# A change to a kernel

A Trainium2 kernel in raw Bass. Each change is traced through the code before it is run; then its result is given, and at the end why.

## The kernel

This version passes the check below. Parts that the changes do not touch are left out, as marked.

~~~python
from contextlib import ExitStack
import concourse.bass as bass
from concourse import mybir
F32 = mybir.dt.float32
BF16 = mybir.dt.bfloat16
ACT = mybir.ActivationFunctionType
ALU = mybir.AluOpType
AX = mybir.AxisListType
P = 128
T = 512
NT = T // P
H = 16
HD = P // H
DM = 64
NC2 = H * DM // P
E = 8
EPS = 1e-5
MASKED = -1e30
G4 = 4
NG = H // G4
# ... lines 21 to 27 left out
ROWS4 = 3 * G4
JOBS4 = ROWS4 * NG
LEAD = 16
BELOW = HD + 1
LAYERS = ["attn_a", "moe_1", "attn_b", "moe_2", "lin_attn", "adapter_1", "rel_attn", "adapter_2"]
def build(nc, a_x, a_wq, a_wk, a_wv, a_wo, b_wattn, b_wout, m_ws, m_bs, m_wg, m_wu, m_wd,
          l_wk, l_wv, l_wq, l_wbeta, l_wout, r_wq, r_wk, r_wv, r_wp, r_bp, r_rel,
          d_gate, d_dw, d_db, d_uw, d_ub, out):
    B = a_x.shape[0]
    F = m_wg.shape[2]
    FT = [(j * P, min(P, F - j * P)) for j in range((F + P - 1) // P)]
    NF = len(FT)
    BN = d_dw.shape[1]
    KD = E * BN // P
    assert (a_x.shape[1], a_x.shape[2]) == (T, P) and r_rel.shape[0] == 2 * P and 2 * BN == P
    with ExitStack() as ctx:
        def sb(name, shape, dt=F32):
            return ctx.enter_context(nc.sbuf_tensor(name, shape, dt))
        def sem(name):
            return ctx.enter_context(nc.semaphore(name))
        ident = sb("ident", [P, P])
# ... lines 49 to 54 stand in the diff
        k_one = sb("k_one", [P, 1])
        spaced_q = [sb(f"spaced_q_{n}", [P, H * BELOW + 24]) for n in "abr"]
        padded_k = [sb(f"padded_k_{n}", [P, H, 32]) for n in "abr"]
        w_a = sb("w_a", [P, 2, P])
        w_b = sb("w_b", [P, 2, P])
        w_r = sb("w_r", [P, 3, P])
        relT = sb("relT", [P, 2, 3 * P], BF16)
        ws = sb("ws", [P, E])
# ... lines 63 to 70 stand in the diff
        wbeta = sb("wbeta", [P, H])
        wout_l = sb("wout_l", [P, NC2, P])
        gateT = sb("gateT", [P, E])
        downT = sb("downT", [P, KD, P])
        upT = sb("upT", [P, KD, P])
        down_b = sb("down_b", [P, KD])
        up_b = sb("up_b", [E, P])
        x = sb("x", [P, NT, P])
        x_next = sb("x_next", [P, NT, P])
        stats = sb("stats", [P, NT, 6])
        moments = sb("moments", [P, NT, 2])
        rstd = sb("rstd", [P, NT])
        xn = sb("xn", [P, NT, P])
        xnT = sb("xnT", [P, T])
        val_row = sb("values", [P, NT, H * BELOW + 24])
        values = val_row[:, :, 0:H * BELOW].rearrange("p t (h d) -> p t h d", h=H)
        WORK = 31400
        work = sb("work", [P, WORK])
        def part(at, shape, dt=F32):
# ... lines 90 to 93 left out
            assert at + words <= WORK, (at + words, WORK)
# ... lines 95 to 114 left out
        q_diag, q_end = part(r_at, [2, H, T], BF16)
        q_parts, at = part(q_end, [2, T + 2], BF16)
# ... lines 117 to 128 left out
        lg, at = part(at, [NT, E])
# ... lines 130 to 153 left out
        d_hid, at = part(at, [KD, T])
        d_up, at = part(at, [KD, P])
# ... lines 156 to 162 left out
        d_w, at = part(at, [E])
        d_s, at = part(at, [1])
        d_w4, at = part(at, [KD])
        d_wT, at = part(at, [P])
        psum = ctx.enter_context(nc.psum_tensor("banks", [P, 8, 512], F32))
        def bank(n):
            return psum[:, n, :]
# ... lines 170 to 173 left out
        zeroed = sem("zeroed")
# ... lines 175 to 187 left out
        xnT_ok = sem("norm_columns")
# ... lines 189 to 201 left out
        a_cols = sem("attn_group_columns")
        a_rows = sem("attn_group_rows")
        a_o = sem("attn_heads_out")
        a_oT = sem("attn_out_transposed")
# ... lines 206 to 217 stand in the diff
        r_diag = sem("rel_diagonals")
        r_a = sem("rel_qk_products")
        r_rows_in = sem("rel_qk_rows")
        r_b = sem("rel_shifted_rows")
# ... lines 222 to 224 left out
        r_pTa = sem("rel_prob_columns_act")
        r_pTv = sem("rel_prob_columns_vec")
# ... lines 227 to 269 left out
        d_exs = sem("ad_exp")
        d_dn = sem("ad_down_products")
        d_hs = sem("ad_hidden")
        d_ws = sem("ad_mix")
# ... lines 274 to 290 stand in the diff
            (stage[:, 6, :], r_wv), (stage[:, 7, :], r_wp),
            (stage[:, 8:10, :], r_rel.rearrange("(j p) d -> p j d", p=P)),
            (stage[:, 10:10 + KD, :], d_dw.rearrange("e c d -> (e c) d").rearrange("(j p) d -> p j d", p=P)),
# ... lines 294 to 300 stand in the diff
            (wg[:, :, :], m_wg.rearrange("e d f -> d e f")), (wu[:, :, :], m_wu.rearrange("e d f -> d e f")),
        ] + [(wd[0:n, :, j, :], m_wd[:, f0:f0 + n, :].rearrange("e f d -> f e d")) for j, (f0, n) in enumerate(FT)]
        lin_loads = [
            (wk_l[:, :], l_wk), (wv_l[:, :], l_wv), (wq_l[:, :], l_wq), (wbeta[:, :], l_wbeta),
# ... lines 305 to 307 left out
        def _(sp):
            with nc.allow_non_contiguous_dma(reason="biases by partition"):
                for dst, src in loads:
                    sp.dma_start(dst, src).then_inc(loaded, 16)
            sp.dma_start(x_next[:, :, :], x_rows[0]).then_inc(x_in, 16)
            for dst, src in expert_loads:
                sp.dma_start(dst, src).then_inc(experts_in, 16)
            for dst, src in lin_loads:
                sp.dma_start(dst, src).then_inc(lin_in, 16)
            sp.nop().then_inc(x_free, 1)
            def turn(b, last):
# ... lines 319 to 329 stand in the diff
                sp.sem_clear(turn_sems)
                sp.nop().then_inc(started, 1)
                sp.wait_ge(x_out, 16 * b + 16)
                if not last:
                    sp.nop().then_inc(x_free, 1)
            with sp.Fori(0, B - 1) as b:
                turn(b, False)
            turn(B - 1, True)
        def column_head(c):
            return (c + 2) % G4
        def pad_bank(i):
            return 3 + i % 4
        def pool_norm(eng, n):
            for t, done in ((0, 8), (2, 12)):
                eng.wait_ge(normed, 12 * n + done)
                eng.tensor_tensor(rstd[:, t:t + 2], rstd[:, t:t + 2], half[:, 0:1].to_broadcast([P, 2]),
                                  ALU.pow).then_inc(rstd_ok, 1)
        def pool_attn(eng, n):
            for c in range(JOBS4):
                G, hh, j = c // ROWS4, column_head(c), c % ROWS4 // G4
                eng.wait_ge(s_exp, JOBS4 * n + c + 1)
                v = prob4[:, G % 2, hh, C_COL[j]:C_COL[j] + P]
                if j == 2:
                    v = bass.AP(v.tensor, v.offset, [list(v.ap[0]), [C_COL[3] - C_COL[2], 2], [1, P]])
# ... lines 354 to 356 left out
        def pool_rel(eng):
            for c in range(P // IC):
                eng.wait_ge(r_even, IC // 8 * (c + 1))
                for b in (0, 4, 7, 8):
                    v = sc[:, :, b, IC * c:IC * c + IC]
                    eng.affine_select(out=v, in_=v, compare_op=ALU.is_ge, fill=MASKED, base=IC * c,
                                      pattern=[[0, H], [1, IC]],
                                      channel_multiplier=-1).then_inc(r_diag, 1)
        def pool_lin(eng):
            eng.wait_ge(xnT_ok, 5)
            eng.memset(l_st[:, :, :, :], 0.0).then_inc(l_zero, 1)
            for i in range(NC2):
# ... lines 369 to 373 left out
                eng.tensor_tensor(l_sqk[:, i % 2, :], k, k, ALU.mult).then_inc(l_sqks, 1)
            eng.wait_ge(l_bok, 1)
            for c in range(NC2 + 2):
                if c < NC2:
                    eng.wait_ge(l_vks, c + 1)
                    v = l_v[:, :, P * c:P * c + P].rearrange("p t (r d) -> p t r d", r=2)
                    eng.tensor_tensor(v, v, l_beta[:, :, 2 * c:2 * c + 2].unsqueeze(3)
                                      .to_broadcast([P, NT, 2, DM]), ALU.mult).then_inc(l_bv, 1)
                if c >= 2:
# ... lines 383 to 385 left out
                    eng.tensor_tensor(v, v, l_tmp[:, c % 2, :, :], ALU.add).then_inc(l_os, 1)
        @block.gpsimd
        def _(eng):
# ... lines 389 to 400 stand in the diff
                              pattern=[[1, P]], channel_multiplier=-1).then_inc(const, 1)
            eng.affine_select(out=keep_ge[:, :], in_=keep_ge[:, :], compare_op=ALU.is_ge, fill=0.0, base=0,
                              pattern=[[-1, P]], channel_multiplier=1).then_inc(const, 1)
            eng.affine_select(out=before[:, :, :], in_=before[:, :, :], compare_op=ALU.is_gt, fill=0.0, base=0,
                              pattern=[[1, E], [-1, E]], channel_multiplier=0).then_inc(const, 1)
            n_const = 4
            v = mask_row[:, T - P:T]
# ... lines 408 to 410 left out
            for hh in range(G4):
                eng.wait_ge(const, n_const)
                eng.affine_select(out=k_one[:, :], in_=k_one[:, :], compare_op=ALU.not_equal, fill=1.0,
# ... lines 414 to 420 stand in the diff
                eng.wait_ge(const, n_const)
                eng.affine_select(out=tab[:, :], in_=tab[:, :], compare_op=ALU.is_gt, fill=0.0, base=width,
                                  pattern=[[width, n]], channel_multiplier=-1).then_inc(const, 1)
                n_const += 1
            assert n_const == CONSTS
            with eng.Fori(0, B) as b:
# ... lines 427 to 430 left out
                pool_norm(eng, 2)
                pool_attn(eng, 1)
                pool_norm(eng, 3)
# ... lines 434 to 441 stand in the diff
                eng.nop().then_inc(ended, 1)
                eng.wait_ge(started, b + 1)
        def act_norm(eng, n):
            half_T = T // 2
            for i in range(2):
                eng.wait_ge(xn_T, 2 * n + i + 1)
                cols = slice(half_T * i, half_T * i + half_T)
                m = eng.activation(xnT[:, cols], bank(6 + i)[:, cols], ACT.Copy)
            m.then_inc(xnT_ok, 1)
        def group_columns(eng, n, G, bk):
# ... lines 452 to 454 left out
            eng.activation(xnT[:, :], bank(bk), ACT.Copy).then_inc(a_cols, 1)
        def act_attn(eng, n, scale):
            for i in range(2 * NG):
                eng.wait_ge(p_qk, 2 * NG * n + i + 1)
                if i % 2 == 0:
                    m = eng.activation(q4[:, i // 2, :], bank(pad_bank(i)), ACT.Copy, scale=scale)
                else:
                    m = eng.activation(k4[:, i // 2, :], bank(pad_bank(i)), ACT.Identity, bias=k_one[:, 0:1])
                m.then_inc(p_st, 1)
            for c in range(JOBS4):
                G, hh, j = c // ROWS4, column_head(c), c % ROWS4 // G4
                if G >= 2 and c % ROWS4 == 0:
                    eng.wait_ge(s_pv, NG * n + G - 1)
                eng.wait_ge(s_col, JOBS4 * n + c + 1)
# ... lines 469 to 474 left out
            eng.activation(xnT[:, :], bank(0), ACT.Copy).then_inc(a_oTs, 1)
        def act_moe(eng, n):
            eng.wait_ge(m_lgd, n + 1)
            eng.activation(ex[:, :, :], lgd[:, :, :], ACT.Exp).then_inc(m_ex, 1)
            for i in range(E * NF):
                w = FT[i % NF][1]
                eng.wait_ge(m_g, E * NF * n + i + 1)
                if i >= 2:
                    eng.wait_ge(m_h, E * NF * n + i - 1)
                eng.activation(silu[0:w, i % 2, :], bank(i % 2)[0:w, :], ACT.Silu).then_inc(m_silu, 1)
        def act_lin(eng):
            eng.wait_ge(l_bz, 1)
            eng.activation(l_beta[:, :, :], bank(6)[:, 0:NT * H].rearrange("p (t h) -> p t h", t=NT),
                           ACT.Exp, scale=-1.0).then_inc(l_be, 1)
            def value_rows(i):
                eng.wait_ge(l_vp, i + 1)
                half, t = i // NT, i % NT
                eng.activation(l_v[:, t, 512 * half:512 * half + 512], bank(2 + i % 2), ACT.Copy).then_inc(l_vr, 1)
            for i in range(2 * NC2):
                dst = (l_qT, l_kT)[i % 2][:, i // 2, :]
                eng.wait_ge(l_pq, i + 1)
                eng.activation(dst, bank(i % 2), ACT.Copy).then_inc(l_qk, 1)
# ... lines 497 to 507 left out
            def columns(c):
                eng.wait_ge(l_oT, c + 1)
                eng.activation(l_kT[:, c, :], bank(6 + c % 2), ACT.Copy).then_inc(l_oTs, 1)
            for c in range(NC2):
# ... lines 512 to 516 left out
                for r in range(2):
                    own = slice(DM * r, DM * r + DM)
                    i = eng.activation(l_st[own, c % 2, :, own],
                                       bank(2 + c % 2)[own, 0:(NT - 1) * P].rearrange("p (u d) -> p u d", d=P)[:, :, own],
                                       ACT.Copy)
# ... lines 522 to 526 left out
        def act_adapter(eng, n):
            eng.wait_ge(d_lgs, n + 1)
            eng.activation(d_ex[:, :], d_lg[:, :], ACT.Exp, bias=d_negm[:, 0:1],
                           accum_out=d_z[:, 0:1]).then_inc(d_exs, 1)
            for k in range(KD):
# ... lines 532 to 542 stand in the diff
            else:
                eng.wait_ge(r_pTa, sum(not vector_copies(b) for b in range(a + 1)))
        def copy_columns(eng, copy, a):
            tiles, hh = row_tiles(a)
            h = G4 * (a // ROWS4) + hh
            eng.wait_ge(r_pT, a + 1)
            bk, col = bank(5 + a % 2), 0
            for t in tiles:
                for first, n in ([(0, 3), (3, 1)] if t == 3 else [(0, t + 1)]):
                    at = SLOT[(first, t)]
                    m = copy(sc[:, h, at:at + 3 * n - 2:3, :],
# ... lines 554 to 565 stand in the diff
                    m = eng.activation(r_cols(0, i // 2), bank(bk), ACT.Copy, scale=scale)
                else:
                    m = eng.activation(r_cols(1, i // 2), bank(bk), ACT.Identity, bias=k_one[:, 0:1])
                m.then_inc(p_st, 1)
            for i in range(4):
                columns_of(i, 4 + i)
            for i in range(P // 8):
                q8 = slice(8 * i, 8 * i + 8)
                eng.wait_ge(r_rel_ok, 2 * i + 2)
                v = bank((2 * i + 1) % 4).rearrange("p (i t h) -> p h t i", i=8, t=NT)
                eng.activation(sc[:, :, 1:10:4, q8], v[:, :, 1:4, :], ACT.Copy)
                eng.activation(sc[:, :, 3, q8], v[:, :, 3, :], ACT.Copy).then_inc(r_odd, 1)
                eng.wait_ge(r_even, i + 1)
                v = bank((2 * i) % 4).rearrange("p (i t h) -> p h t i", i=8, t=NT)
                eng.activation(sc[:, :, 2:7:4, q8], v[:, :, 2:4, :], ACT.Copy).then_inc(r_late, 1)
            def qk_rows_in(a):
# ... lines 582 to 584 left out
                N = C_N[a % ROWS4 // G4]
                eng.activation(r_rows[:, a % NROWS, 0:N], bank(a % 3)[:, 0:N], ACT.Copy).then_inc(r_rows_in, 1)
            def exps(a):
# ... lines 588 to 590 left out
                for n, t in enumerate(tiles):
                    v = r_rows[:, a % NROWS, col:col + (t + 1) * P]
                    m = eng.activation(v, v, ACT.Exp, scale=-1.0, bias=r_neg_max[:, a % NROWS, n:n + 1])
                    col += (t + 1) * P
                m.then_inc(r_p, 1)
            def copies(b):
                for a in range(BURST * b, BURST * b + BURST):
                    if not vector_copies(a):
                        copy_columns(eng, lambda out, in_: eng.activation(out, in_, ACT.Copy), a).then_inc(r_pTa, 1)
            for b in range(BURSTS + 2):
# ... lines 601 to 613 stand in the diff
            eng.wait_ge(a_oT, 3)
            eng.activation(xnT[:, :], bank(0), ACT.Copy).then_inc(a_oTs, 1)
        @block.scalar
        def _(eng):
            eng.wait_ge(weights, 6)
            with eng.Fori(0, B) as b:
                act_norm(eng, 0)
                act_attn(eng, 0, float(HD) ** -0.5)
# ... lines 622 to 637 left out
        def pe_norm(eng, n):
            for t in range(NT):
                eng.wait_ge(xn_ok, 4 * n + t + 1)
                m = eng.transpose(bank(6 + t // 2)[:, P * t:P * t + P], xn[:, t, :], ident[:, :])
                if t % 2 == 1:
                    m.then_inc(xn_T, 1)
        def group_rows(eng, n, G, bk):
            eng.wait_ge(a_cols, NG * n + G + 1)
# ... lines 646 to 652 stand in the diff
            m.then_inc(a_oT, 1)
# ... lines 654 to 660 stand in the diff
            def project(i):
                if i >= 4:
                    eng.wait_ge(p_st, 2 * NG * n + i - 3)
                for hh in range(G4):
                    h = G4 * (i // 2) + hh
                    w_h = padded_k[n][:, h, :] if i % 2 else spaced_q[n][:, BELOW * h:BELOW * h + 32]
                    m = eng.matmul(bank(pad_bank(i))[32 * hh:32 * hh + 32, :], w_h, xnT[:, :],
                                   start=True, stop=True)
                m.then_inc(p_qk, 1)
            def score_rows(k):
                G = k // ROWS4
                tiles, hh = row_tiles(k)
                if k % ROWS4 == 0:
                    eng.wait_ge(p_st, 2 * NG * n + 2 * G + 2)
                if k >= 3:
                    eng.wait_ge(s_max, JOBS4 * n + k - 2)
                own = slice(32 * hh, 32 * hh + 32)
                col = 0
                for t in tiles:
                    N = (t + 1) * P
                    m = eng.matmul(bank(k % 3)[:, col:col + N], q4[own, G, P * t:P * t + P], k4[own, G, 0:N],
# ... lines 682 to 684 left out
            def max_columns(G):
                eng.wait_ge(s_max, JOBS4 * n + ROWS4 * (G + 1))
# ... lines 687 to 694 left out
            def score_columns(c):
# ... lines 696 to 698 left out
                if c >= 3:
                    eng.wait_ge(s_exp, JOBS4 * n + c - 2)
                else:
                    eng.wait_ge(p_st, 2 * NG * (n + 1))
                own = slice(32 * hh, 32 * hh + 32)
# ... lines 704 to 710 left out
            def weigh_group(G, keys):
                last = min(keys[-1], 2)
                eng.wait_ge(s_keep, JOBS4 * n + ROWS4 * G + G4 * (last + 1))
# ... lines 714 to 722 left out
            eng.wait_ge(xnT_ok, 2 * n + 1)
            project(0)
            project(1)
            for t in range(NT):
                m = eng.matmul(bank(7)[:, P * t:P * t + P], xnT[:, P * t:P * t + P], w[:, 0, :],
# ... lines 728 to 734 left out
            for k in range(2 * NG + 1, JOBS4 + LEAD):
                if k < JOBS4:
                    score_rows(k)
                if k >= LEAD:
                    c = k - LEAD
                    G, at = c // ROWS4, c % ROWS4
# ... lines 741 to 746 left out
                        weigh_group(G - 1, [2, 3])
                    if G >= 1 and at == 9:
                        group_rows(eng, n, G - 1, 6 + (G - 1) % 2)
                if k % ROWS4 == 2 and ROWS4 <= k < JOBS4 + 3:
# ... lines 751 to 762 stand in the diff
                if e >= 2:
                    eng.wait_ge(m_acc, E * n + e - 1)
                for t in range(NT):
                    for j, (_, w) in enumerate(FT):
                        m = eng.matmul(bank(4 + e % 2)[:, P * t:P * t + P],
                                       hidden[0:w, e % 2, j, P * t:P * t + P], wd[0:w, e, j, :],
                                       start=(j == 0), stop=(j == NF - 1))
                m.then_inc(m_y, 1)
            for e in range(E):
                for j, (f0, w) in enumerate(FT):
                    i = NF * e + j
                    if i >= 2:
                        eng.wait_ge(m_silu, E * NF * n + i - 1)
                    eng.matmul(bank(i % 2)[0:w, :], wg[:, e, f0:f0 + w], xnT[:, :],
                               start=True, stop=True).then_inc(m_g, 1)
                    if i >= 2:
                        eng.wait_ge(m_h, E * NF * n + i - 1)
                    eng.matmul(bank(2 + i % 2)[0:w, :], wu[:, e, f0:f0 + w], xnT[:, :],
# ... lines 781 to 784 left out
        def pe_lin(eng):
            eng.wait_ge(lin_in, 16 * len(lin_loads))
            eng.wait_ge(xnT_ok, 5)
            for t in range(NT):
                m = eng.matmul(bank(6)[:, H * t:H * t + H], xnT[:, P * t:P * t + P], wbeta[:, :],
# ... lines 790 to 863 left out
            def transposes(c):
# ... lines 865 to 867 left out
                for t in range(NT):
                    m = eng.transpose(bank(6 + c % 2)[:, P * t:P * t + P], l_v[:, t, P * c:P * c + P], ident[:, :])
# ... lines 870 to 885 left out
        def pe_adapter(eng, n):
            eng.wait_ge(xnT_ok, (6, 8)[n])
            for k in range(KD):
                eng.matmul(bank(k), downT[:, k, :], xnT[:, :], start=True, stop=True).then_inc(d_dn, 1)
                if k == 0:
                    eng.wait_ge(d_pool, n + 1)
# ... lines 892 to 909 stand in the diff
                    h = G4 * (i // 2) + hh
                    w_h = padded_k[2][:, h, :] if i % 2 else spaced_q[2][:, BELOW * h:BELOW * h + 32]
                    m = eng.matmul(bank(bk)[32 * hh:32 * hh + 32, :], w_h, xnT[:, :], start=True, stop=True)
                m.then_inc(p_qk, 1)
            eng.wait_ge(xnT_ok, 7)
            eng.matmul(bank(0), w[:, 0, :], xnT[:, :], start=True, stop=True).then_inc(r_q_raw, 1)
            for t in range(NT):
# ... lines 917 to 925 stand in the diff
                    k = 2 * i + par
                    if i >= 2:
                        eng.wait_ge((r_even, r_odd)[par], i - 1)
                    if i >= 2 and par == 0:
                        eng.wait_ge(r_late, i - 1)
                    for q in range(8 * i, 8 * i + 8):
                        first = (P * par - q) % (2 * P)
                        out = bank(k % 4)[:, 64 * (q % 8):64 * (q % 8) + 64].rearrange("p (t h) -> p t h", t=NT)
                        for n, (rp, qp) in enumerate([(0, 0), (0, 1), (1, 0)]):
                            q_now = q_diag[:, qp, :, :].rearrange("p h (t i) -> p i t h", t=NT)[:, q]
# ... lines 936 to 938 left out
            def qk_rows(a):
                tiles, hh = row_tiles(a)
                G = a // ROWS4
                if a % ROWS4 == 0:
                    eng.wait_ge(p_st, 4 * NG + 2 * G + 2)
                own = slice(32 * hh, 32 * hh + 32)
                if a >= BURST:
                    eng.wait_ge(r_rows_in, a - BURST + 1)
                col = 0
                for t in tiles:
                    N = (t + 1) * P
                    m = eng.matmul(bank(a % 3)[:, col:col + N], r_cols(0, G)[own, P * t:P * t + P],
                                   r_cols(1, G)[own, 0:N], start=True, stop=True)
                    col += N
                m.then_inc(r_a, 1)
            def shifted_rows(a):
                tiles, hh = row_tiles(a)
                h = G4 * (a // ROWS4) + hh
# ... lines 957 to 959 left out
                for t in tiles:
                    for s in range(t + 1):
                        m = eng.transpose(bank(3 + a % 2)[:, col:col + P], sc[:, h, SLOT[(s, t)], :], ident[:, :])
                        col += P
                m.then_inc(r_b, 1)
            def columns(a):
# ... lines 966 to 968 left out
                    wait_copied(eng, a - 2)
                for col in range(0, P * sum(t + 1 for t in tiles), P):
                    m = eng.transpose(bank(5 + a % 2)[:, col:col + P], r_rows[:, a % NROWS, col:col + P],
# ... lines 972 to 978 stand in the diff
                for s in keys:
                    at = SLOT[(s, s)]
                    for hh in range(G4):
                        h = G4 * G + hh
                        m = eng.matmul(bank(7)[32 * hh:32 * hh + 32, P * s:T],
# ... lines 984 to 992 left out
            for b in range(BURSTS + 2):
                jobs = range(BURST * b, BURST * b + BURST)
                if b < BURSTS:
# ... lines 996 to 999 left out
                for a in jobs:
                    if b < BURSTS:
                        shifted_rows(a)
                    if b >= 2:
                        columns(a - 2 * BURST)
# ... lines 1005 to 1010 left out
                        eng.wait_ge(p_st, 6 * NG)
                    weigh_group(b // 4 - 1, range(NT))
                if b >= 7 and b % 4 == 3:
# ... lines 1014 to 1020 stand in the diff
            eng.wait_ge(const, CONSTS)
            for n in range(NSTAGE):
                m = eng.transpose(bank(n // 4)[:, P * (n % 4):P * (n % 4) + P], stage[:, n, :], ident[:, :])
                if n % 4 == 3 or n == NSTAGE - 1:
                    m.then_inc(stage_T, 1)
            eng.transpose(bank(6)[:, 0:E], stage_gate[0:E, :], ident[0:E, 0:E]).then_inc(stage_T, 1)
# ... lines 1027 to 1047 left out
        def _(eng):
            steps = [0]
            def link(ins):
                steps[0] += 1
                ins.then_inc(step, 1)
                eng.wait_ge(step, steps[0])
            def flat(n):
                return bank(n).rearrange("p (t d) -> p t d", t=NT)
            def norm(n, rest_of_x=None):
# ... lines 1057 to 1075 left out
                for t in range(NT):
                    eng.wait_ge(rstd_ok, 2 * n + t // 2 + 1)
                    eng.tensor_scalar(xn[:, t, :], src[:, t, :], moments[:, t, 0:1], rstd[:, t:t + 1],
                                      ALU.subtract, ALU.mult).then_inc(xn_ok, 1)
            def add_to_x(bk, done, n, src=x):
                def half(i):
                    eng.wait_ge(done, 2 * n + i + 1)
                    tiles = slice(2 * i, 2 * i + 2)
                    eng.tensor_tensor(x[:, tiles, :], src[:, tiles, :],
                                      bank(bk + i)[:, 0:2 * P].rearrange("p (t d) -> p t d", t=2),
                                      ALU.add).then_inc(x_done, 1)
# ... lines 1087 to 1091 left out
            def heads_out(n, G, bk, inv):
# ... lines 1093 to 1095 left out
                eng.tensor_tensor(
                    xn[:, :, HD * G4 * G:HD * G4 * (G + 1)].rearrange("p t (h d) -> p t h d", h=G4),
                    o[:, :, :, 0:HD], inv[:, G % 2, :, :].unsqueeze(3).to_broadcast([P, NT, G4, HD]),
                    ALU.mult).then_inc(a_o, 1)
            def attn(n):
# ... lines 1101 to 1103 left out
                def row_max(k):
                    G = k // ROWS4
                    tiles, hh = row_tiles(k)
                    eng.wait_ge(s_row, JOBS4 * n + k + 1)
                    if G >= 2:
                        eng.wait_ge(s_maxT, NG * n + G - 1)
                    if k >= 2:
                        eng.wait_ge(s_max, JOBS4 * n + k - 1)
                    col = 0
                    for t in tiles:
                        N = (t + 1) * P
                        m = eng.tensor_tensor_reduce(out=summed[:, k % 2, col:col + N], in0=bank(k % 3)[:, col:col + N],
                                                     in1=mask_row[:, T - N:T], scale=1.0, scalar=MASKED,
                                                     op0=ALU.add, op1=ALU.max,
                                                     accum_out=max_tile[:, G % 2, t, 32 * hh + HD:32 * hh + BELOW])
# ... lines 1119 to 1124 left out
                for k in range(JOBS4 + 3):
                    if k < JOBS4:
                        row_max(k)
                    for G in range(2):
                        if k == ROWS4 * (G + 1) + LEAD + 9:
                            heads_out(n, G, 6 + G, rden4)
                    if k % ROWS4 == 2 and k >= ROWS4:
                        shift_q(k // ROWS4 - 1)
                for G in range(2, NG):
                    heads_out(n, G, 6 + G % 2, rden4)
                if n == 0:
                    eng.wait_ge(x_free, 1)
# ... lines 1137 to 1144 stand in the diff
                mine = lg[:, :, :].unsqueeze(3).to_broadcast([P, NT, E, E])
                other = lg[:, :, :].unsqueeze(2).to_broadcast([P, NT, E, E])
                link(eng.tensor_tensor(eq[:, :, :, :], other, mine, ALU.is_equal))
                link(eng.tensor_tensor(eq[:, :, :, :], eq[:, :, :, :],
                                       before[:, :, :].unsqueeze(1).to_broadcast([P, NT, E, E]), ALU.mult))
                link(eng.tensor_tensor(gt[:, :, :, :], other, mine, ALU.is_gt))
                link(eng.tensor_tensor(gt[:, :, :, :], gt[:, :, :, :], eq[:, :, :, :], ALU.add))
                link(eng.tensor_reduce(rank[:, :, :], gt[:, :, :, :], AX.X, ALU.add))
                eng.wait_ge(m_ex, n + 1)
                link(eng.scalar_tensor_tensor(out=mix[:, :, :], in0=rank[:, :, :], scalar=2.0, in1=ex[:, :, :],
                                              op0=ALU.is_lt, op1=ALU.mult))
                link(eng.tensor_reduce(tot[:, :], mix[:, :, :], AX.X, ALU.add))
                link(eng.reciprocal(tot[:, :], tot[:, :]))
                eng.tensor_tensor(mix[:, :, :], mix[:, :, :], tot[:, :].unsqueeze(2).to_broadcast([P, NT, E]),
                                  ALU.mult).then_inc(m_mix, 1)
                def add(e):
# ... lines 1161 to 1165 left out
                    for t in range(NT):
                        i = eng.scalar_tensor_tensor(out=x[:, t, :], in0=bank(4 + e % 2)[:, P * t:P * t + P],
                                                     scalar=mix[:, t, e:e + 1], in1=x[:, t, :],
                                                     op0=ALU.mult, op1=ALU.add)
# ... lines 1170 to 1173 left out
                for e in range(E):
                    for j, (_, w) in enumerate(FT):
                        i = NF * e + j
                        eng.wait_ge(m_u, E * NF * n + i + 1)
                        eng.wait_ge(m_silu, E * NF * n + i + 1)
                        if e >= 2:
                            eng.wait_ge(m_y, E * n + e - 1)
                        eng.tensor_tensor(hidden[0:w, e % 2, j, :], silu[0:w, i % 2, :], bank(2 + i % 2)[0:w, :],
                                          ALU.mult).then_inc(m_h, 1)
# ... lines 1183 to 1185 left out
            def lin():
# ... lines 1187 to 1189 left out
                def reduce_keys(j):
                    half, t = j // NT, j % NT
                    eng.wait_ge(l_sqks, j + 1)
                    eng.tensor_reduce(l_ssum[:, 1, t, 8 * half:8 * half + 8],
                                      l_sqk[:, j % 2, :].rearrange("p (h d) -> p h d", d=DM), AX.X,
                                      ALU.add).then_inc(l_ssk, 1)
# ... lines 1196 to 1203 left out
                eng.tensor_copy(l_ssum[:, 0, :, :].rearrange("p t h -> p (t h)"),
                                bank(5)[:, 0:NT * H]).then_inc(l_ssc, 1)
# ... lines 1206 to 1216 left out
                def scale_values(c):
# ... lines 1218 to 1220 left out
                    eng.tensor_tensor(dst, src,
                                      l_inv[:, 1, :, 2 * c:2 * c + 2].unsqueeze(3).to_broadcast([P, NT, 2, DM]),
                                      ALU.mult).then_inc(l_vks, 1)
                def mask_scores(c):
                    for r in range(2):
# ... lines 1226 to 1229 left out
                        eng.tensor_tensor(l_wt[:, c % 2, r, :, :], flat(r),
                                          keep_ge[:, :].unsqueeze(1).to_broadcast([P, NT, P]),
                                          ALU.mult).then_inc(l_wts, 1)
                def sum_states(c):
# ... lines 1234 to 1236 left out
                    eng.tensor_tensor(s[0], s[0], s[1], ALU.add).then_inc(l_sums, 1)
                def scale_out(c):
# ... lines 1239 to 1243 left out
                    eng.tensor_tensor(dst, o,
                                      l_inv[:, 0, :, 2 * c:2 * c + 2].unsqueeze(3).to_broadcast([P, NT, 2, DM]),
                                      ALU.mult).then_inc(l_ts, 1)
# ... lines 1247 to 1257 left out
            def adapter(n):
                eng.wait_ge(xnT_ok, (6, 8)[n])
                link(eng.tensor_reduce(pooled[:, 0:1], xnT[:, :], AX.X, ALU.add))
                eng.tensor_scalar(pool_rep[:, :], pooled[:, 0:1].to_broadcast([P, P]), 1.0 / T, None,
                                  ALU.mult).then_inc(d_pool, 1)
                eng.wait_ge(d_gate_ok, n + 1)
                link(eng.tensor_copy(d_lg[:, :], bank(6)[:, 0:E]))
                eng.tensor_reduce(d_negm[:, 0:1], d_lg[:, :], AX.X, ALU.max, negate=True).then_inc(d_lgs, 1)
                mine = d_lg[:, :].unsqueeze(2).to_broadcast([P, E, E])
                other = d_lg[:, :].unsqueeze(1).to_broadcast([P, E, E])
                link(eng.tensor_tensor(d_eq[:, :, :], other, mine, ALU.is_equal))
                link(eng.tensor_tensor(d_eq[:, :, :], d_eq[:, :, :], before[:, :, :], ALU.mult))
                link(eng.tensor_tensor(d_gt[:, :, :], other, mine, ALU.is_gt))
                link(eng.tensor_tensor(d_gt[:, :, :], d_gt[:, :, :], d_eq[:, :, :], ALU.add))
                link(eng.tensor_reduce(d_rank[:, :], d_gt[:, :, :], AX.X, ALU.add))
                eng.wait_ge(d_exs, n + 1)
                link(eng.scalar_tensor_tensor(out=d_w[:, :], in0=d_rank[:, :], scalar=2.0, in1=d_ex[:, :],
                                              op0=ALU.is_lt, op1=ALU.mult))
                link(eng.tensor_reduce(d_s[:, 0:1], d_w[:, :], AX.X, ALU.add))
                link(eng.scalar_tensor_tensor(out=d_s[:, 0:1], in0=d_z[:, 0:1], scalar=1e-8, in1=d_s[:, 0:1],
                                              op0=ALU.mult, op1=ALU.add))
                link(eng.reciprocal(d_s[:, 0:1], d_s[:, 0:1]))
                eng.tensor_scalar(d_w[:, :], d_w[:, :], d_s[:, 0:1], None, ALU.mult).then_inc(d_ws, 1)
                eng.wait_ge(d_ws, n + 1)
                link(eng.tensor_scalar(d_w4[:, :], d_w[:, 0:E:2], pair_of[:, 0:1], None, ALU.mult))
                link(eng.scalar_tensor_tensor(out=d_w4[:, :], in0=d_w[:, 1:E:2], scalar=pair_of[:, 1:2],
                                              in1=d_w4[:, :], op0=ALU.mult, op1=ALU.add))
# ... lines 1285 to 1305 stand in the diff
                    q8 = slice(8 * i, 8 * i + 8)
                    below = strict[:, q8].unsqueeze(1)
                    eng.tensor_tensor(sc[:, :, 0:9:4, q8], v[:, :, 0:3, :],
                                      below.unsqueeze(1).to_broadcast([P, H, 3, 8]), ALU.mult)
                    eng.tensor_tensor(sc[:, :, 7, q8], v[:, :, 3, :], below.to_broadcast([P, H, 8]),
                                      ALU.mult).then_inc(r_even, 1)
                def row_max(a):
# ... lines 1313 to 1316 left out
                    for n, t in enumerate(tiles):
                        cols = slice(col, col + (t + 1) * P)
                        rows = r_rows[:, a % NROWS, cols]
                        m = eng.tensor_tensor_reduce(out=rows, in0=rows, in1=bank(3 + a % 2)[:, cols], scale=-1.0,
                                                     scalar=-MASKED, op0=ALU.add, op1=ALU.min,
                                                     accum_out=r_neg_max[:, a % NROWS, n:n + 1])
                        col += (t + 1) * P
                    m.then_inc(r_max, 1)
                for b in range(BURSTS + 2):
                    for a in range(BURST * b, BURST * b + BURST):
                        if b < BURSTS:
# ... lines 1328 to 1339 stand in the diff
            b4 = [bank(n).rearrange("p (j d) -> p j d", d=P) for n in range(8)]
            b_qk = bank(0)[:, 0:2 * P].rearrange("p (j h d) -> p j h d", j=2, h=H)
            r_qk = bank(1)[:, 0:2 * P].rearrange("p (j h d) -> p j h d", j=2, h=H)
            for n, qk in enumerate((stage_qk[:, :, :].rearrange("p j (h d) -> p j h d", h=H), b_qk, r_qk)):
                eng.tensor_copy(spaced_q[n][:, 0:H * BELOW].rearrange("p (h d) -> p h d", h=H)[:, :, 0:HD],
                                qk[:, 0])
                eng.tensor_copy(padded_k[n][:, :, 0:HD], qk[:, 1])
# ... lines 1347 to 1366 left out
            eng.wait_ge(const, CONSTS)
# ... lines 1368 to 1410 left out
~~~

## The check

Each version is built for the chip and then run in the instruction-level simulator with its race detector on. The run must end, and the outputs must be finite and agree with the reference within bounds. A version can fail by a data race, a semaphore race, a deadlock, NaN or inf, wrong values, a read of memory that it has not written, or a refusal by the build. The simulator fills memory that was never written with NaN and refuses most reads of bytes that still belong to an earlier tile.

## Change 1, to the kernel above

~~~diff
--- before.py
+++ after.py
@@ -49,6 +49,7 @@
         keep_ge = sb("keep_ge", [P, P])
         strict = sb("strict", [P, P])
         half = sb("half", [P, 1])
+        head_of = sb("head_of", [P, H])
         pair_of = sb("pair_of", [P, 2])
         before = sb("before", [P, E, E])
         mask_row = sb("mask_row", [P, T])
@@ -63,8 +64,10 @@
         wg = sb("wg", [P, E, F])
         wu = sb("wu", [P, E, F])
         wd = sb("wd", [P, E, NF, P])
-        bp_all = sb("bp_all", [P, P])
-        bs_all = sb("bs_all", [P, E])
+        assert FT[-1][1] <= 96
+        bp_row = wd[96:97, 0, NF - 1, :]
+        ones_row = wd[96:97, 1, NF - 1, :]
+        bs_row = wd[96:97, 2, NF - 1, 0:E]
         wk_l = sb("wk_l", [P, H * DM])
         wv_l = sb("wv_l", [P, H * DM])
         wq_l = sb("wq_l", [P, H * DM])
@@ -206,12 +209,12 @@
         a_oTs = sem("attn_out_columns")
         a_y = sem("attn_out_projected")
         r_q_raw = sem("rel_q_products")
-        r_zero = sem("rel_diagonal_zeroed")
         r_hi = sem("rel_q_part_hi")
         r_lo = sem("rel_q_part_lo")
-        r_qd = sem("rel_q_on_diagonal")
+        r_shift = sem("rel_q_shifted")
+        r_qdv = sem("rel_q_spread_vec")
+        r_qda = sem("rel_q_spread_act")
         r_rel_ok = sem("rel_products")
-        r_based = sem("rel_bias_added")
         r_even = sem("rel_even_blocks")
         r_late = sem("rel_even_blocks_act")
         r_odd = sem("rel_odd_blocks")
@@ -274,17 +277,15 @@
         d_ups = sem("ad_up_scaled")
         d_wTp = sem("ad_mix_transposed")
         d_wTs = sem("ad_mix_column")
-        d_bias = sem("ad_mixed_bias")
-        d_based = sem("ad_bias_added")
         d_y = sem("ad_up_products")
         ended = sem("turn_ended")
         turn_sems = range(x_free.num, ended.num + 1)
         x_rows = a_x.rearrange("b (t p) d -> b p t d", p=P)
         out_rows = out.rearrange("b (t p) d -> b p t d", p=P)
-        CONSTS = 4 + 1 + G4 + 2
+        CONSTS = 4 + 1 + G4 + 4
         block = ctx.enter_context(nc.Block())
         loads = [
-            (ws[:, :], m_ws), (bs_all[:, :], bass.AP(m_bs.tensor, m_bs.offset, [[0, P], [1, E]])),
+            (ws[:, :], m_ws), (bs_row, m_bs.rearrange("(a n) -> a n", a=1)),
             (stage_qk[:, 0, :], a_wq), (stage_qk[:, 1, :], a_wk), (w_a[:, 0, :], a_wv), (w_a[:, 1, :], a_wo),
             (stage[:, 0:3, :], b_wattn.rearrange("(j p) d -> p j d", p=P)),
             (stage[:, 3, :], b_wout), (stage[:, 4, :], r_wq), (stage[:, 5, :], r_wk),
@@ -294,7 +295,7 @@
             (stage[:, 10 + KD:10 + 2 * KD, :].rearrange("p j (e c) -> p (j e) c", e=2),
              d_uw.rearrange("e d c -> d e c")),
             (stage_gate[0:E, :], d_gate),
-            (bp_all[:, :], bass.AP(r_bp.tensor, r_bp.offset, [[0, P], [1, P]])),
+            (bp_row, r_bp.rearrange("(a n) -> a n", a=1)),
             (up_b[:, :], d_ub), (down_b[:, :], d_db.rearrange("e c -> (e c)").rearrange("(k p) -> p k", p=P)),
         ]
         expert_loads = [
@@ -319,11 +320,6 @@
                 if not last:
                     sp.wait_ge(x_done, 2)
                     sp.dma_start(x_next[:, :, :], x_rows[b + 1]).then_inc(x_in, 16)
-                sp.wait_ge(r_zero, 1)
-                sp.wait_ge(r_lo, 1)
-                for h in range(H):
-                    own = slice(HD * h, HD * h + HD)
-                    sp.dma_start(q_diag[own, :, h, :], q_parts[own, :, 0:T]).then_inc(r_qd, 16)
                 sp.wait_ge(x_done, 16)
                 sp.dma_start(out_rows[b], x[:, :, :]).then_inc(x_out, 16)
                 sp.wait_ge(ended, 4)
@@ -389,12 +385,14 @@
             zeros = [ident, mask_row, k_one, val_row] + spaced_q + padded_k
             for z in zeros:
                 eng.memset(z[...], 0.0).then_inc(zeroed, 1)
-            for o in (keep_ge, strict, pair_of, before):
-                eng.memset(o[...], 1.0).then_inc(zeroed, 1)
+            for o in (keep_ge, strict, head_of, pair_of, before):
+                eng.memset(o if o is ones_row else o[...], 1.0).then_inc(zeroed, 1)
             eng.memset(half[:, :], -0.5).then_inc(zeroed, 1)
-            eng.wait_ge(zeroed, len(zeros) + 5)
+            eng.wait_ge(zeroed, len(zeros) + 6)
+            eng.memset(ones_row, 1.0).then_inc(zeroed, 1)
+            eng.wait_ge(zeroed, len(zeros) + 7)
             eng.memset(values[:, :, :, HD:HD + 1], 1.0).then_inc(zeroed, 1)
-            eng.wait_ge(zeroed, len(zeros) + 6)
+            eng.wait_ge(zeroed, len(zeros) + 8)
             eng.affine_select(out=ident[:, :], in_=ident[:, :], compare_op=ALU.not_equal, fill=1.0, base=0,
                               pattern=[[-1, P]], channel_multiplier=1).then_inc(const, 1)
             eng.affine_select(out=strict[:, :], in_=strict[:, :], compare_op=ALU.is_gt, fill=0.0, base=0,
@@ -414,7 +412,7 @@
                                   base=-(32 * hh + HD), pattern=[[0, 1]],
                                   channel_multiplier=1).then_inc(const, 1)
                 n_const += 1
-            for tab, n, width in ((pair_of, 2, DM),):
+            for tab, n, width in ((head_of, H, HD), (pair_of, 2, DM)):
                 eng.affine_select(out=tab[:, :], in_=tab[:, :], compare_op=ALU.is_ge, fill=0.0, base=0,
                                   pattern=[[-width, n]], channel_multiplier=1).then_inc(const, 1)
                 n_const += 1
@@ -434,8 +432,6 @@
                 pool_norm(eng, 4)
                 pool_lin(eng)
                 pool_norm(eng, 5)
-                eng.wait_ge(xnT_ok, 6)
-                eng.memset(q_diag[:, :, :, :], 0.0).then_inc(r_zero, 1)
                 pool_norm(eng, 6)
                 pool_rel(eng)
                 pool_norm(eng, 7)
@@ -532,11 +528,14 @@
                 eng.wait_ge(d_dn, KD * n + k + 1)
                 eng.activation(d_hid[:, k, :], bank(k), ACT.Gelu, bias=down_b[:, k:k + 1]).then_inc(d_hs, 1)
             eng.wait_ge(d_wTp, n + 1)
-            eng.activation(d_wT[0:E, :], bank(6)[0:E, 0:P], ACT.Copy).then_inc(d_wTs, 1)
+            eng.activation(d_wT[0:E, :], bank(5)[0:E, 0:P], ACT.Copy).then_inc(d_wTs, 1)
         def row_tiles(k):
             return ([3], [2], [1, 0])[k % ROWS4 // G4], k % G4
+        BURST = 3
+        BURSTS = JOBS4 // BURST
+        ACT_HEADS = 6
         def vector_copies(a):
-            return a % ROWS4 // G4 != 1
+            return a % BURST != 1
         def wait_copied(eng, a):
             if vector_copies(a):
                 eng.wait_ge(r_pTv, sum(vector_copies(b) for b in range(a + 1)))
@@ -554,12 +553,15 @@
                              bk[:, col:col + n * P].rearrange("p (s i) -> p s i", s=n))
                     col += n * P
             return m
-        BURST = 3
-        BURSTS = JOBS4 // BURST
         def act_rel(eng):
             scale = float(HD) ** -0.5
             eng.wait_ge(r_q_raw, 1)
             eng.activation(q_parts[:, 0, 1:T + 1], bank(0), ACT.Copy, scale=scale).then_inc(r_hi, 1)
+            eng.wait_ge(r_hi, 1)
+            eng.wait_ge(r_shift, 1)
+            for h in range(H - ACT_HEADS, H):
+                m = eng.activation(q_diag[:, 0, h, :], q_parts[:, 0, 0:T], ACT.Copy, scale=head_of[:, h:h + 1])
+            m.then_inc(r_qda, 1)
             def columns_of(i, bk):
                 eng.wait_ge(p_qk, 4 * NG + i + 1)
                 if i % 2 == 0:
@@ -601,13 +603,13 @@
                 if b < BURSTS:
                     for a in range(BURST * b, BURST * b + BURST):
                         qk_rows_in(a)
+                if b >= 2:
+                    copies(b - 2)
+                if b < 4:
+                    columns_of(4 + b, 7)
                 if 1 <= b <= BURSTS:
                     for a in range(BURST * (b - 1), BURST * b):
                         exps(a)
-                if b < 4:
-                    columns_of(4 + b, 7)
-                if b >= 2:
-                    copies(b - 2)
                 if b >= 7 and b % 4 == 3:
                     group_columns(eng, 2, b // 4 - 1, 7)
             group_columns(eng, 2, NG - 1, 7)
@@ -646,7 +648,7 @@
             for t in range(NT):
                 m = eng.transpose(bank(bk)[:, P * t:P * t + P], xnT[:, P * t:P * t + P], ident[:, :])
             m.then_inc(a_rows, 1)
-        def pe_out(eng, n, w_out):
+        def pe_out(eng, n, w_out, bias):
             eng.wait_ge(a_o, NG * (n + 1))
             for t in range(NT):
                 m = eng.transpose(bank(0)[:, P * t:P * t + P], xn[:, t, :], ident[:, :])
@@ -654,7 +656,9 @@
             eng.wait_ge(a_oTs, n + 1)
             for t in range(NT):
                 o = bank(1 + t // 2)[:, P * (t % 2):P * (t % 2) + P]
-                m = eng.matmul(o, xnT[:, P * t:P * t + P], w_out, start=True, stop=True)
+                m = eng.matmul(o, xnT[:, P * t:P * t + P], w_out, start=True, stop=bias is None)
+                if bias is not None:
+                    m = eng.matmul(o, ones_row, bias, start=False, stop=True)
                 if t % 2 == 1:
                     m.then_inc(a_y, 1)
         def pe_attn(eng, n, w):
@@ -751,12 +755,13 @@
                     max_columns(k // ROWS4 - 1)
             weigh_group(NG - 1, [2, 3])
             group_rows(eng, n, NG - 1, 6 + (NG - 1) % 2)
-            pe_out(eng, n, w[:, 1, :])
+            pe_out(eng, n, w[:, 1, :], None)
         def pe_moe(eng, n):
             eng.wait_ge(experts_in, 16 * len(expert_loads))
             eng.wait_ge(xnT_ok, 2 * n + 2)
             for t in range(NT):
-                m = eng.matmul(bank(6)[:, E * t:E * t + E], xnT[:, P * t:P * t + P], ws[:, :], start=True, stop=True)
+                eng.matmul(bank(6)[:, E * t:E * t + E], xnT[:, P * t:P * t + P], ws[:, :], start=True, stop=False)
+                m = eng.matmul(bank(6)[:, E * t:E * t + E], ones_row, bs_row, start=False, stop=True)
             m.then_inc(m_logit, 1)
             def down(e):
                 eng.wait_ge(m_h, NF * (E * n + e + 1))
@@ -892,18 +897,17 @@
                     eng.matmul(bank(6)[:, 0:E], pool_rep[:, :], gateT[:, :], start=True,
                                stop=True).then_inc(d_gate_ok, 1)
             eng.wait_ge(d_ws, n + 1)
-            eng.transpose(bank(6)[0:E, 0:P], d_w[:, :], ident[:, :]).then_inc(d_wTp, 1)
+            eng.transpose(bank(5)[0:E, 0:P], d_w[:, :], ident[:, :]).then_inc(d_wTp, 1)
+            eng.wait_ge(d_wTs, n + 1)
             eng.wait_ge(d_hs, KD * (n + 1))
             eng.wait_ge(d_ups, n + 1)
             for t in range(NT):
                 o = bank(4 + t // 2)[:, P * (t % 2):P * (t % 2) + P]
                 for k in range(KD):
-                    m = eng.matmul(o, d_hid[:, k, P * t:P * t + P], d_up[:, k, :], start=(k == 0), stop=(k == KD - 1))
+                    eng.matmul(o, d_hid[:, k, P * t:P * t + P], d_up[:, k, :], start=(k == 0), stop=False)
+                m = eng.matmul(o, d_wT[0:E, :], up_b[:, :], start=False, stop=True)
                 if t % 2 == 1:
                     m.then_inc(d_y, 1)
-                if t == 0:
-                    eng.wait_ge(d_wTs, n + 1)
-                    eng.matmul(bank(7)[:, 0:P], d_wT[0:E, :], up_b[:, :], start=True, stop=True).then_inc(d_bias, 1)
         def pe_rel(eng, w):
             def project(i, bk):
                 for hh in range(G4):
@@ -917,9 +921,11 @@
                 m = eng.matmul(bank(1)[:, P * t:P * t + P], xnT[:, P * t:P * t + P], w[:, 1, :],
                                start=True, stop=True)
             m.then_inc(p_v, 1)
+            eng.wait_ge(r_lo, 1)
             for i in range(4):
                 project(i, 4 + i)
-            eng.wait_ge(r_qd, 16 * H)
+            eng.wait_ge(r_qdv, 1)
+            eng.wait_ge(r_qda, 1)
             eng.wait_ge(a_v, 3)
             for i in range(P // 8):
                 for par in range(2):
@@ -972,7 +978,7 @@
                                       ident[:, :])
                 m.then_inc(r_pT, 1)
             def weigh_group(G, keys):
-                wait_copied(eng, ROWS4 * G + 2 * G4 - 1)
+                wait_copied(eng, ROWS4 * (G + 1) - 2)
                 wait_copied(eng, ROWS4 * (G + 1) - 1)
                 if G >= 1:
                     eng.wait_ge(a_o, 2 * NG + G)
@@ -1014,7 +1020,7 @@
                     group_rows(eng, 2, b // 4 - 1, 7)
             weigh_group(NG - 1, range(NT))
             group_rows(eng, 2, NG - 1, 7)
-            pe_out(eng, 2, w[:, 2, :])
+            pe_out(eng, 2, w[:, 2, :], bp_row)
         @block.tensor
         def _(eng):
             eng.wait_ge(loaded, 16 * len(loads))
@@ -1137,8 +1143,7 @@
                 return add_to_x(1, a_y, n, x if n else x_next)
             def moe(n):
                 eng.wait_ge(m_logit, n + 1)
-                link(eng.tensor_tensor(lg[:, :, :], bank(6)[:, 0:NT * E].rearrange("p (t e) -> p t e", t=NT),
-                                       bs_all[:, :].unsqueeze(1).to_broadcast([P, NT, E]), ALU.add))
+                link(eng.tensor_copy(lg[:, :, :], bank(6)[:, 0:NT * E].rearrange("p (t e) -> p t e", t=NT)))
                 link(eng.tensor_reduce(top[:, :], lg[:, :, :], AX.X, ALU.max))
                 eng.tensor_tensor(lgd[:, :, :], lg[:, :, :], top[:, :].unsqueeze(2).to_broadcast([P, NT, E]),
                                   ALU.subtract).then_inc(m_lgd, 1)
@@ -1285,21 +1290,22 @@
                 for k in range(KD):
                     i = eng.tensor_scalar(d_up[:, k, :], upT[:, k, :], d_w4[:, k:k + 1], None, ALU.mult)
                 i.then_inc(d_ups, 1)
-                eng.wait_ge(d_bias, n + 1)
-                eng.tensor_tensor(x[:, :, :], x[:, :, :], bank(7)[:, 0:P].unsqueeze(1).to_broadcast([P, NT, P]),
-                                  ALU.add).then_inc(d_based, 1)
-                eng.wait_ge(d_based, n + 1)
                 return add_to_x(4, d_y, n)
             def rel():
-                eng.memset(q_parts[:, 0:2, 0:1], 0.0)
+                eng.memset(q_parts[:, 0:2, 0:1], 0.0).then_inc(r_shift, 1)
                 eng.wait_ge(r_hi, 1)
                 eng.scalar_tensor_tensor(out=q_parts[:, 1, 1:T + 1], in0=bank(0), scalar=float(HD) ** -0.5,
                                          in1=q_parts[:, 0, 1:T + 1], op0=ALU.mult,
                                          op1=ALU.subtract).then_inc(r_lo, 1)
+                eng.wait_ge(r_shift, 1)
+                for h in range(H - ACT_HEADS):
+                    eng.tensor_scalar(q_diag[:, 0, h, :], q_parts[:, 0, 0:T], head_of[:, h:h + 1], None, ALU.mult)
+                eng.wait_ge(r_lo, 1)
+                for h in range(H):
+                    m = eng.tensor_scalar(q_diag[:, 1, h, :], q_parts[:, 1, 0:T], head_of[:, h:h + 1], None, ALU.mult)
+                m.then_inc(r_qdv, 1)
                 eng.wait_ge(p_v, 3)
                 copy_values(1)
-                eng.tensor_tensor(x[:, :, :], x[:, :, :], bp_all[:, :].unsqueeze(1).to_broadcast([P, NT, P]),
-                                  ALU.add).then_inc(r_based, 1)
                 for i in range(P // 8):
                     eng.wait_ge(r_rel_ok, 2 * i + 1)
                     v = bank((2 * i) % 4).rearrange("p (i t h) -> p h t i", i=8, t=NT)
@@ -1328,12 +1334,9 @@
                             row_max(a)
                         if b >= 8 and a == BURST * b and b % 4 == 0:
                             heads_out(2, b // 4 - 2, 7, r_rden)
-                    if b >= 2:
-                        for a in range(BURST * (b - 2), BURST * (b - 1)):
-                            if vector_copies(a):
-                                copy_columns(eng, eng.tensor_copy, a).then_inc(r_pTv, 1)
+                        if b >= 2 and vector_copies(a - 2 * BURST):
+                            copy_columns(eng, eng.tensor_copy, a - 2 * BURST).then_inc(r_pTv, 1)
                 heads_out(2, NG - 1, 7, r_rden)
-                eng.wait_ge(r_based, 1)
                 return add_to_x(1, a_y, 2)
             for n in range((NSTAGE + 3) // 4):
                 eng.wait_ge(stage_T, n + 1)
~~~

### Trace

1. Hunks in order.
 - New `head_of` [128,16]. `bp_all` and `bs_all` go; `bp_row`, `ones_row`, `bs_row` are rows of `wd` at partition 96, index j = NF-1, under `assert FT[-1][1] <= 96`.
 - Semaphores: `r_zero`, `r_qd`, `r_based`, `d_bias`, `d_based` out; `r_shift`, `r_qdv`, `r_qda` in. `CONSTS` 11 to 13.
 - Two bias loads become single-row. SP loses the diagonal DMAs.
 - Pool: memsets of `head_of` and `ones_row`, `zeroed` counts, a table; loses the `q_diag` memset.
 - ACT: `d_wT` from bank 5; `ACT_HEADS`; `vector_copies` by `a % BURST`; spread of 6 heads; `copies(b - 2)` moves forward.
 - PE: bias matmuls in `pe_out`, `pe_moe`, `pe_adapter`; an `r_lo` wait; new spread waits; `weigh_group` waits.
 - DVE: copy of logits, no bias adds, spread of `q_diag`, interleaved copies.

2. Do the bias rows survive the expert load? `expert_loads` writes `wd[0:n, :, j, :]`; for j = NF-1, n is at most 96 by the assert, so partition 96 is outside it. Full-height loads have another j. Expert indices 0, 1, 2 are below E = 8. `down` reads `wd[0:w, e, j, :]` and never touches row 96. PE waits `loaded, 16 * len(loads)`, which covers both rows; the list keeps its length. The value of F is not printed; the assert is taken on the rest of the code.

3. `ones_row` and the counts. `zeros` has 4+3+3 = 10 tiles, giving 10. The five ones tiles give 15 and `half` 16: the wait `len(zeros) + 6` = 16. `ones_row` makes 17, waited; `values` makes 18, waited as `+ 8`. The first `const` increment follows that wait on Pool, so PE's `eng.wait_ge(const, CONSTS)` implies `ones_row` has landed. `const`: 4, 1 for the mask row (its lines left out; the constant keeps that term), 4 for `hh`, then two tables of two selects each: 13. This matches.

4. `head_of` values: the first select keeps p - 8h >= 0; the second keeps 8 + 8h - p > 0. Column h is 1 exactly on partitions 8h to 8h+7, the rows the removed DMA took with `own`.

5. Are the added K = 1 matmuls legal, and do they accumulate? Both operands start at partition 96, one of the allowed starts. In `pe_out`, tile t = 0 is start=True then ones times bias with start=False, before t = 1 starts. The Trainium skill's PSUM page says a first matmul clears status bits over the whole bank but not data; t = 1's clear in bank 1 therefore leaves t = 0's closed sum intact. The same order holds in `pe_moe` (32 columns of bank 6) and in the adapter (four K = 128 matmuls, then K = 8). No two groups are open in one bank together.

6. Could the partial-height matmul collide with its neighbour as another row tile? The neighbours have K = 128 and use all row groups, including group 96 or group 0. The hazard in the Trainium skill's PSUM page is between different row tiles of one tiling mode; a full-array matmul shares the row group with the short one. These are not disjoint row tiles, though some residual uncertainty stays.

7. Removed waits: SP waited `r_zero` and `r_lo`, PE waited `r_qd`. Who now writes all of `q_diag` before the products? Part 0: DVE heads 0 to 9, ACT heads 10 to 15. Part 1: DVE heads 0 to 15. PE waits `r_qdv` and `r_qda`, each on the last instruction of its engine's strict FIFO. Every element is written, zeros through the multiply, so the memset is not needed.

8. Inputs of the spread: `q_parts[:, 0, 0:T]` is column 0 (memset, `r_shift`) plus ACT's columns (`r_hi`). ACT waits both; DVE waits both; part 1 also waits `r_lo`. In `ACT.Copy` the scale is an fp32 [128,1] pointer, a form ACTIVATE takes; the DVE scalar is likewise [P,1].

9. Is `q_diag` written while an older tenant of `work` is read? The old memset came after `xnT_ok` 6; the new writes follow `r_q_raw`, behind `xnT_ok` 7, so they come later than before. Could the moved ACT `columns_of` writes overwrite `q_parts`? The layout of `r_cols` is left out. The old diagonal DMAs also read `q_parts` unordered with the first four `columns_of` calls, so an overlap there would have been a race in the version stated to pass; the moved calls wait for `p_qk` of `project(4 + b, 7)`, which PE issues only after `r_qdv` and `r_qda`, behind the last reads of `q_parts` by the spread. No printed line puts them together.

10. Cycle at the start of rel: PE issues raw q, v and waits `r_lo`. ACT gives `r_hi` from `r_q_raw`; DVE gives `r_shift` first, then `r_lo`. Neither needs `p_qk`. DVE then reaches `r_qdv`, waits `p_v` (already issued) and gives `a_v`. ACT gives `r_qda` before `columns_of(0)`. No ring forms. Bank 0 is rewritten only after `r_qdv` and `r_qda`, past both its readers.

11. Adapter bank 5. KD = 4, so down products use banks 0 to 3, the gate bank 6. The transpose writes bank 5 after `d_ws`; ACT reads it and gives `d_wTs`; PE waits that before writing banks 4 and 5. ACT reaches that copy after its Gelu loop, which needs only `d_dn`, already issued. `d_w` has equal rows, since `pool_rep` repeats the pooled vector, so `d_wT[0:E, :]` times `up_b` gives the bias for each token. The second adapter finds rel's bank 5 readers finished, through `xnT_ok` 8.

12. Removing `d_based` and `r_based`: DVE no longer writes x inside these layers, so `add_to_x` reads the preceding layer's x, which the norm has already consumed to produce the columns feeding the products. `x_done` still gets two per layer for adapters and rel.

13. Burst loop, b = 2. PE: shifted 6, columns 0, shifted 7, columns 1, shifted 8, columns 2. DVE: max 6, copy 0, max 7, max 8, copy 2. ACT: rows in 6 to 8, copy 1, `columns_of(6, 7)`, exps 3 to 5. Columns 2 waits copy 0, which DVE does before max 7, and shifted 7 is already out. Columns 0 needs exps 0, done by ACT at b = 1. Middle, b = 9: columns 21 waits copy 19 (19 % 3 = 1, ACT at b = 8, fed by PE's columns 19 at b = 8). Last, b = 17: columns 45 to 47; copies 45 and 47 by DVE, 46 by ACT. ACT's `copies` before `exps` delays exps of burst b-1 only until PE's burst b columns, which need burst b-2's exps. No cycle, as far as the printed waits go; lines 996-999 and 966-968 are partly left out.

14. `weigh_group` G: jobs 12G+10 (remainder 1, ACT) and 12G+11 (remainder 2, DVE). `wait_copied` counts all earlier copies of each engine, so the whole group is covered. The old pair would have missed an engine's tail; the new one matches the split.

15. Names: `BURST`, `BURSTS` and `ACT_HEADS` are defined ahead of every call. SBUF use shrinks. All new semaphores lie between `x_free` and `ended`, so `sem_clear(turn_sems)` resets them.

16. Forecast: no fault is found. The riskiest new access is the read of `ones_row` and the bias rows inside `wd`, closed by the `<= 96` assert together with PE's `loaded` and `const` waits; next is the reordered burst loop, closed by the job trace in step 13. A pass is expected.

Verdict before the run: it passes the check (chance of passing: 82 in 100).

### Result

The version passed the check. It also gave the right result on a Trainium2 chip.

## Why change 1 passed

A near version failed with a data race:

~~~text
RaceCondition: Single-core race (core 0)
READ(work) without proper synchronization with prior op WRITE(work) which is Activation instruction #452, but this READ is only synchronized with Activation instructions through #450.
Prior Instruction I-1543 : ACT Activation out=[dt.float32@work_set+17920:[[31400, 128], [1, 128]]] in=[dt.float32@banks_set+2816:[[4096, 128], [1, 128]], 0, 1, 0] func=ActivationFunctionType.Copy  update:S[rel_prob_columns_act]++1
[cut]
~~~

From that version to this one:

~~~diff
--- before.py
+++ after.py
@@ -979,5 +979,5 @@
                 m.then_inc(r_pT, 1)
             def weigh_group(G, keys):
-                wait_copied(eng, ROWS4 * G + 2 * G4 - 1)
+                wait_copied(eng, ROWS4 * (G + 1) - 2)
                 wait_copied(eng, ROWS4 * (G + 1) - 1)
                 if G >= 1:
~~~

It holds because `weigh_group` waits for the last copy of each engine. `vector_copies` became `a % BURST != 1`, so within group G (jobs 12G to 12G+11) ACT copies jobs 12G+1, +4, +7 and +10, and DVE the other eight. The new pair waits for 12G+10 (remainder 1, ACT) and 12G+11 (remainder 2, DVE). `wait_copied` counts all of an engine's copies up to that job, so the group is covered.

The near version kept `ROWS4 * G + 2 * G4 - 1` = 12G+7. That is ACT's third of four copies, and this pair leaves 12G+10 unwaited. The message's writer is an ACT Copy that increments `rel_prob_columns_act`. It reads 128 words at bank offset 2816 = 5·512 + 256, which is column 256 of bank 5: an even job of tiles `[1, 0]`, its t = 0 part. Only 12G+10 fits; G is not established here. The reader is cut from the message; likely it is a PE matmul of `weigh_group`.

Under the old split ACT copied 12G+4 to 12G+7, so the same line named ACT's last job and protected the kernel. The rule, that a reader must be synchronized with each writer's last write to what it reads, comes from the code and the message.

The trace in hindsight. Step 14 decided it: it computed 12G+10 for ACT and 12G+11 for DVE, and said that the old pair "would have missed an engine's tail", which the near run shows.

Step 2 is too wide in "never touches row 96": if NF exceeds 1, `down` reads partition 96 of every earlier j, with w = 128; it misses that row only at j = NF-1, where the biases lie. F is not printed.

Steps 9, 13 and 15 rest partly on left-out lines (the `r_cols` layout, parts of the burst loop, where `x_free` is declared). The chip's right result settles step 6's doubt for this kernel: these partial-height bias matmuls did no visible harm.

To carry over. When a change redistributes jobs between two engines, recompute for each later reader which job is each engine's last, and check that the waits name those jobs under the new split.
